# Re-segmentation of the routed-expert work from four segments to five, with new start steps for expert tiles and a new timetable for the output chunks

A Trainium2 kernel in raw Bass, reviewed for correctness before it was run.

## The reference

~~~python
import numpy as np
import jax
import jax.numpy as jnp
def _softmax(x, axis=-1):
    return jax.nn.softmax(x, axis=axis)
def _gelu(x):
    return jax.nn.gelu(x, approximate=True)
def _silu(x):
    return jax.nn.silu(x)
def _sigmoid(x):
    return jax.nn.sigmoid(x)
def _layernorm(x, axis=-1, eps=1e-05):
    m = jnp.mean(x, axis=axis, keepdims=True)
    v = jnp.var(x, axis=axis, keepdims=True)
    return (x - m) / jnp.sqrt(v + eps)
def _scatter_add(tgt, idx, src, axis=0):
    return tgt.at[idx].add(src)
def _segment_sum(src, seg, n):
    return jax.ops.segment_sum(src, seg, n)
kernel_name = 'mk_cond_resid_d2_seqx_r4_dc1de0'
def setup_inputs(seed: int=0):
    np.random.seed(seed)
    _w = jnp.asarray
    def _rec_inputs():
        import jax
        import jax.numpy as jnp
        _rk = jax.random.key(seed)
        x = -0.0002928 + 1 * jax.random.normal(jax.random.fold_in(_rk, 1), (16, 256, 256), jnp.float32)
        _lenS = 256 - jax.random.randint(jax.random.fold_in(_rk, 7), (16,), 0, max(1, 256 // 4) + 1, jnp.int32)
        _lenS2 = 256 - jax.random.randint(jax.random.fold_in(_rk, 8), (16,), 0, max(1, 256 // 4) + 1, jnp.int32)
        cond_64 = -0.0184271 + 1.00439 * jax.random.normal(jax.random.fold_in(_rk, 12), (16, 64), jnp.float32)
        _validS = jnp.arange(256)[None, :] < _lenS[:, None]
        _validS2 = jnp.arange(256)[None, :] < _lenS2[:, None]
        _causal = jnp.tril(jnp.ones((256, 256), dtype=bool))
        mask_BxS_bf1 = jnp.ones((16, 256), dtype=bool)
        return (x, cond_64, mask_BxS_bf1)
    x, cond_64, mask_BxS_bf1 = _rec_inputs()
    def _L0_cond_setup():
        import jax, jax.numpy as jnp
        import numpy as np
        DIM = 256
        HEADS = 16
        DIM_HEAD = 64
        SCALE = 8.0
        def ln(x, g, eps=1e-05):
            mean = x.mean(axis=-1, keepdims=True)
            var = ((x - mean) ** 2).mean(axis=-1, keepdims=True)
            return (x - mean) * jax.lax.rsqrt(var + eps) * g
        def l2norm(t):
            n = jnp.maximum(jnp.linalg.norm(t, axis=-1, keepdims=True), 1e-12)
            return t / n
        def rel_pos_bias(n, w0, b0, g0, w1, b1, g1, w2, b2, dtype):
            pos = jnp.arange(-n + 1, n, dtype=dtype)[:, None]
            h = jax.nn.silu(ln(pos @ w0 + b0, g0))
            h = jax.nn.silu(ln(h @ w1 + b1, g1))
            h = h @ w2 + b2
            i = jnp.arange(n)
            idx = i[:, None] - i[None, :] + n - 1
            bias = h[idx]
            return jnp.transpose(bias, (2, 0, 1))
        key = jax.random.key(seed)
        ks = jax.random.split(key, 16)
        b, n = (2, 512)
        inner = HEADS * DIM_HEAD
        s = 0.02
        return {'x': jax.random.normal(ks[0], (b, n, DIM), jnp.float32), 'mask': jnp.ones((b, n), dtype=bool), 'g_norm': jnp.ones((DIM,), jnp.float32), 'Wq': jax.random.normal(ks[1], (DIM, inner), jnp.float32) * s, 'Wkv': jax.random.normal(ks[2], (DIM, 2 * DIM_HEAD), jnp.float32) * s, 'q_scale': jnp.ones((DIM_HEAD,), jnp.float32), 'k_scale': jnp.ones((DIM_HEAD,), jnp.float32), 'null_kv': jax.random.normal(ks[3], (2, DIM_HEAD), jnp.float32), 'null_attn_bias': jax.random.normal(ks[4], (HEADS,), jnp.float32), 'w0': jax.random.normal(ks[5], (1, DIM), jnp.float32) * s, 'b0': jnp.zeros((DIM,), jnp.float32), 'g0': jnp.ones((DIM,), jnp.float32), 'w1': jax.random.normal(ks[6], (DIM, DIM), jnp.float32) * s, 'b1': jnp.zeros((DIM,), jnp.float32), 'g1': jnp.ones((DIM,), jnp.float32), 'w2': jax.random.normal(ks[7], (DIM, HEADS), jnp.float32) * s, 'b2': jnp.zeros((HEADS,), jnp.float32), 'Wout': jax.random.normal(ks[8], (inner, DIM), jnp.float32) * s, 'g_out': jnp.ones((DIM,), jnp.float32)}
    _L0_cond_all = _L0_cond_setup()
    _L0_cond_in = {k: v for k, v in _L0_cond_all.items() if k in ('g_norm', 'Wq', 'Wkv', 'q_scale', 'k_scale', 'null_attn_bias', 'w0', 'b0', 'g0', 'w1', 'b1', 'g1', 'w2', 'b2', 'Wout', 'g_out')}
    del _L0_cond_all
    def _L1_cond_setup():
        import jax, jax.numpy as jnp
        import numpy as np
        B, S, H = (4, 512, 256)
        E = 8
        M = 128
        K = 2
        N_SHARED = 2
        SM = M * N_SHARED
        G = 64
        GE_TEMP = 1.0
        ALPHA = 0.001
        SEQ_AUX = True
        NORM_TOPK = True
        COS_TEMP = 0.78
        CONS_ALPHA = 0.01
        LEAKY_SLOPE = 0.01
        EPS_COS = 1e-08
        def _leaky(x):
            return jnp.where(x >= 0, x, LEAKY_SLOPE * x)
        def _moe_forward(hidden_states, g, wt, wg, w_gate, w_up, w_down, sw_gate, sw_up, sw_down):
            b, s, h = hidden_states.shape
            x = hidden_states.reshape(-1, h)
            T = x.shape[0]
            logits_h = x @ wt.T
            logits_g = g @ wg.T
            logits_g = jnp.repeat(logits_g, s, axis=0)
            logits = (logits_h + logits_g / GE_TEMP) / (1.0 + 1.0 / GE_TEMP)
            scores = jax.nn.softmax(logits, axis=-1)
            topk_w, topk_idx = jax.lax.top_k(scores, K)
            if K > 1 and NORM_TOPK:
                topk_w = topk_w / (topk_w.sum(-1, keepdims=True) + 1e-20)
            onehot = jax.nn.one_hot(topk_idx.reshape(b, s * K), E, dtype=jnp.float32)
            ce = onehot.sum(1) / (s * K / E)
            aux_loss = (ce * scores.reshape(b, s, E).mean(1)).sum(1).mean() * ALPHA
            gp = _leaky(jnp.einsum('th,ehm->etm', x, w_gate))
            up = jnp.einsum('th,ehm->etm', x, w_up)
            y_all = jnp.einsum('etm,emh->eth', gp * up, w_down)
            y_sel = y_all[topk_idx, jnp.arange(T)[:, None], :]
            y = (y_sel * topk_w[..., None]).sum(1).reshape(b, s, h)
            p = _leaky(hidden_states @ sw_gate) * (hidden_states @ sw_up) @ sw_down
            y = y + p
            num = jnp.sum(y * p, -1)
            den = jnp.maximum(jnp.linalg.norm(y, axis=-1), EPS_COS) * jnp.maximum(jnp.linalg.norm(p, axis=-1), EPS_COS)
            closs = CONS_ALPHA * jnp.mean(num / den / (1.0 + COS_TEMP))
            return (y, aux_loss + closs)
        key = jax.random.key(seed)
        ks = jax.random.split(key, 12)
        sh = 1.0 / np.sqrt(H)
        sm = 1.0 / np.sqrt(M)
        ssm = 1.0 / np.sqrt(SM)
        sg = 1.0 / np.sqrt(G)
        return {'hidden_states': jax.random.normal(ks[0], (B, S, H), jnp.float32), 'g': jax.random.normal(ks[1], (B, G), jnp.float32), 'wt': jax.random.uniform(ks[2], (E, H), jnp.float32, -sh, sh), 'wg': jax.random.uniform(ks[3], (E, G), jnp.float32, -sg, sg), 'w_gate': jax.random.uniform(ks[4], (E, H, M), jnp.float32, -sh, sh), 'w_up': jax.random.uniform(ks[5], (E, H, M), jnp.float32, -sh, sh), 'w_down': jax.random.uniform(ks[6], (E, M, H), jnp.float32, -sm, sm), 'sw_gate': jax.random.uniform(ks[7], (H, SM), jnp.float32, -sh, sh), 'sw_up': jax.random.uniform(ks[8], (H, SM), jnp.float32, -sh, sh), 'sw_down': jax.random.uniform(ks[9], (SM, H), jnp.float32, -ssm, ssm)}
    _L1_cond_all = _L1_cond_setup()
    _L1_cond_in = {k: v for k, v in _L1_cond_all.items() if k in ('wt', 'wg', 'w_gate', 'w_up', 'w_down', 'sw_gate', 'sw_up', 'sw_down')}
    del _L1_cond_all
    return {'x': x, 'cond_64': cond_64, 'mask_BxS_bf1': mask_BxS_bf1, 'L0_cond_g_norm': _L0_cond_in['g_norm'], 'L0_cond_Wq': _L0_cond_in['Wq'], 'L0_cond_Wkv': _L0_cond_in['Wkv'], 'L0_cond_q_scale': _L0_cond_in['q_scale'], 'L0_cond_k_scale': _L0_cond_in['k_scale'], 'L0_cond_null_attn_bias': _L0_cond_in['null_attn_bias'], 'L0_cond_w0': _L0_cond_in['w0'], 'L0_cond_b0': _L0_cond_in['b0'], 'L0_cond_g0': _L0_cond_in['g0'], 'L0_cond_w1': _L0_cond_in['w1'], 'L0_cond_b1': _L0_cond_in['b1'], 'L0_cond_g1': _L0_cond_in['g1'], 'L0_cond_w2': _L0_cond_in['w2'], 'L0_cond_b2': _L0_cond_in['b2'], 'L0_cond_Wout': _L0_cond_in['Wout'], 'L0_cond_g_out': _L0_cond_in['g_out'], 'L1_cond_wt': _L1_cond_in['wt'], 'L1_cond_wg': _L1_cond_in['wg'], 'L1_cond_w_gate': _L1_cond_in['w_gate'], 'L1_cond_w_up': _L1_cond_in['w_up'], 'L1_cond_w_down': _L1_cond_in['w_down'], 'L1_cond_sw_gate': _L1_cond_in['sw_gate'], 'L1_cond_sw_up': _L1_cond_in['sw_up'], 'L1_cond_sw_down': _L1_cond_in['sw_down']}
def reference(x, cond_64, mask_BxS_bf1, L0_cond_g_norm, L0_cond_Wq, L0_cond_Wkv, L0_cond_q_scale, L0_cond_k_scale, L0_cond_null_attn_bias, L0_cond_w0, L0_cond_b0, L0_cond_g0, L0_cond_w1, L0_cond_b1, L0_cond_g1, L0_cond_w2, L0_cond_b2, L0_cond_Wout, L0_cond_g_out, L1_cond_wt, L1_cond_wg, L1_cond_w_gate, L1_cond_w_up, L1_cond_w_down, L1_cond_sw_gate, L1_cond_sw_up, L1_cond_sw_down):
    import jax
    import jax.numpy as jnp
    def _L0_cond_ref(x, mask, g_norm, Wq, Wkv, q_scale, k_scale, null_kv, null_attn_bias, w0, b0, g0, w1, b1, g1, w2, b2, Wout, g_out):
        import jax, jax.numpy as jnp
        import numpy as np
        DIM = 256
        HEADS = 16
        DIM_HEAD = 64
        SCALE = 8.0
        def ln(x, g, eps=1e-05):
            mean = x.mean(axis=-1, keepdims=True)
            var = ((x - mean) ** 2).mean(axis=-1, keepdims=True)
            return (x - mean) * jax.lax.rsqrt(var + eps) * g
        def l2norm(t):
            n = jnp.maximum(jnp.linalg.norm(t, axis=-1, keepdims=True), 1e-12)
            return t / n
        def rel_pos_bias(n, w0, b0, g0, w1, b1, g1, w2, b2, dtype):
            pos = jnp.arange(-n + 1, n, dtype=dtype)[:, None]
            h = jax.nn.silu(ln(pos @ w0 + b0, g0))
            h = jax.nn.silu(ln(h @ w1 + b1, g1))
            h = h @ w2 + b2
            i = jnp.arange(n)
            idx = i[:, None] - i[None, :] + n - 1
            bias = h[idx]
            return jnp.transpose(bias, (2, 0, 1))
        b, n, _ = x.shape
        xn = ln(x, g_norm)
        q = (xn @ Wq).reshape(b, n, HEADS, DIM_HEAD).transpose(0, 2, 1, 3)
        kv = xn @ Wkv
        k, v = (kv[..., :DIM_HEAD], kv[..., DIM_HEAD:])
        nk = jnp.broadcast_to(null_kv[0], (b, 1, DIM_HEAD))
        nv = jnp.broadcast_to(null_kv[1], (b, 1, DIM_HEAD))
        k = jnp.concatenate([nk, k], axis=1)
        v = jnp.concatenate([nv, v], axis=1)
        q = l2norm(q) * q_scale
        k = l2norm(k) * k_scale
        sim = jnp.einsum('bhid,bjd->bhij', q, k) * SCALE
        bias = rel_pos_bias(n, w0, b0, g0, w1, b1, g1, w2, b2, q.dtype)
        null_bias = jnp.broadcast_to(null_attn_bias[:, None, None], (HEADS, n, 1))
        attn_bias = jnp.concatenate([null_bias, bias], axis=-1)
        sim = sim + attn_bias
        neg = -jnp.finfo(sim.dtype).max
        causal = jnp.triu(jnp.ones((n, n + 1), dtype=bool), k=2)
        sim = jnp.where(causal, neg, sim)
        m = jnp.pad(mask, ((0, 0), (1, 0)), constant_values=True)[:, None, None, :]
        sim = jnp.where(m, sim, neg)
        attn = jax.nn.softmax(sim, axis=-1)
        out = jnp.einsum('bhij,bjd->bhid', attn, v)
        out = out.transpose(0, 2, 1, 3).reshape(b, n, HEADS * DIM_HEAD)
        return ln(out @ Wout, g_out)
    def _L1_cond_ref(hidden_states, g, wt, wg, w_gate, w_up, w_down, sw_gate, sw_up, sw_down):
        import jax, jax.numpy as jnp
        import numpy as np
        B, S, H = (4, 512, 256)
        E = 8
        M = 128
        K = 2
        N_SHARED = 2
        SM = M * N_SHARED
        G = 64
        GE_TEMP = 1.0
        ALPHA = 0.001
        SEQ_AUX = True
        NORM_TOPK = True
        COS_TEMP = 0.78
        CONS_ALPHA = 0.01
        LEAKY_SLOPE = 0.01
        EPS_COS = 1e-08
        def _leaky(x):
            return jnp.where(x >= 0, x, LEAKY_SLOPE * x)
        def _moe_forward(hidden_states, g, wt, wg, w_gate, w_up, w_down, sw_gate, sw_up, sw_down):
            b, s, h = hidden_states.shape
            x = hidden_states.reshape(-1, h)
            T = x.shape[0]
            logits_h = x @ wt.T
            logits_g = g @ wg.T
            logits_g = jnp.repeat(logits_g, s, axis=0)
            logits = (logits_h + logits_g / GE_TEMP) / (1.0 + 1.0 / GE_TEMP)
            scores = jax.nn.softmax(logits, axis=-1)
            topk_w, topk_idx = jax.lax.top_k(scores, K)
            if K > 1 and NORM_TOPK:
                topk_w = topk_w / (topk_w.sum(-1, keepdims=True) + 1e-20)
            onehot = jax.nn.one_hot(topk_idx.reshape(b, s * K), E, dtype=jnp.float32)
            ce = onehot.sum(1) / (s * K / E)
            aux_loss = (ce * scores.reshape(b, s, E).mean(1)).sum(1).mean() * ALPHA
            gp = _leaky(jnp.einsum('th,ehm->etm', x, w_gate))
            up = jnp.einsum('th,ehm->etm', x, w_up)
            y_all = jnp.einsum('etm,emh->eth', gp * up, w_down)
            y_sel = y_all[topk_idx, jnp.arange(T)[:, None], :]
            y = (y_sel * topk_w[..., None]).sum(1).reshape(b, s, h)
            p = _leaky(hidden_states @ sw_gate) * (hidden_states @ sw_up) @ sw_down
            y = y + p
            num = jnp.sum(y * p, -1)
            den = jnp.maximum(jnp.linalg.norm(y, axis=-1), EPS_COS) * jnp.maximum(jnp.linalg.norm(p, axis=-1), EPS_COS)
            closs = CONS_ALPHA * jnp.mean(num / den / (1.0 + COS_TEMP))
            return (y, aux_loss + closs)
        y, _ = _moe_forward(hidden_states, g, wt, wg, w_gate, w_up, w_down, sw_gate, sw_up, sw_down)
        return y
    x = x + _L0_cond_ref(x, mask_BxS_bf1, L0_cond_g_norm, L0_cond_Wq, L0_cond_Wkv, L0_cond_q_scale, L0_cond_k_scale, cond_64, L0_cond_null_attn_bias, L0_cond_w0, L0_cond_b0, L0_cond_g0, L0_cond_w1, L0_cond_b1, L0_cond_g1, L0_cond_w2, L0_cond_b2, L0_cond_Wout, L0_cond_g_out)
    x = x + _L1_cond_ref(x, cond_64, L1_cond_wt, L1_cond_wg, L1_cond_w_gate, L1_cond_w_up, L1_cond_w_down, L1_cond_sw_gate, L1_cond_sw_up, L1_cond_sw_down)
    return x
_drawn_inputs = setup_inputs
def setup_inputs(seed=0):
    import zlib
    import numpy as np
    out = dict(_drawn_inputs(seed))
    spreads = {'L0_cond_g_norm': (1.0, 0.2),
     'L0_cond_q_scale': (1.0, 0.2),
     'L0_cond_k_scale': (1.0, 0.2),
     'L0_cond_b0': (0.0, 0.268),
     'L0_cond_g0': (1.0, 0.6),
     'L0_cond_b1': (0.0, 0.332),
     'L0_cond_g1': (1.0, 0.6),
     'L0_cond_b2': (0.0, 0.429),
     'L0_cond_g_out': (1.0, 0.2)}
    factors = {}
    for name, (base, spread) in spreads.items():
        noise = np.random.default_rng([zlib.crc32(name.encode()), seed]).standard_normal(out[name].shape)
        drawn = base * np.exp(spread * noise) if base else spread * noise
        out[name] = jnp.asarray(drawn.astype(out[name].dtype))
    for name, factor in factors.items():
        out[name] = (out[name] * factor).astype(out[name].dtype)
    return out
~~~

## The kernel before

This version passed the check below.

Parts that the change does not touch are left out, as marked.

~~~python
from contextlib import ExitStack
import numpy as np
import concourse.bass as bass
from concourse import mybir
ALU = mybir.AluOpType
ACT = mybir.ActivationFunctionType
AX = mybir.AxisListType.X
F32 = mybir.dt.float32
BF16 = mybir.dt.bfloat16
F32R = mybir.dt.float32r
U8 = mybir.dt.uint8
U32 = mybir.dt.uint32
I32 = mybir.dt.int32
P = 128
B, N, D = 16, 256, 256
HEADS, DH = 16, 64
PAIRS = HEADS // 2
KC = D // P
E, SHARED = 8, 2
BLOCKS = E + SHARED
COND = 64
NULL_ROWS = 64
TOK = 512
TILES = TOK // P
BB = TOK // N
ROUNDS = B * N // TOK
GROUPS = 4
STEPS = 4
ALL = GROUPS * STEPS
GH = 2 * STEPS
KVN = 2 * DH + HEADS
LN_EPS = 1e-5
BIG = 1e30
LEAKY = 0.01
SEG_LEN = (2, 3, 2, 1)
SEGS = len(SEG_LEN)
SEG_FIRST = tuple(sum(SEG_LEN[:s]) for s in range(SEGS))
SEG_LAST = tuple(sum(SEG_LEN[:s + 1]) - 1 for s in range(SEGS))
SEG_OF = tuple(s for s in range(SEGS) for _ in range(SEG_LEN[s]))
MOST = max(SEG_LEN)
EDGES = MOST * TILES
SEG_TILES = tuple(2 * n * TILES + E - 1 for n in SEG_LEN)
UNIT0 = tuple(sum(SEG_TILES[:s]) for s in range(SEGS + 1))
ROOM = tuple(n * TOK + P for n in SEG_LEN)
ROWS = tuple(E * n + P for n in ROOM)
UNITS = UNIT0[-1]
UNIT_SEG = tuple(s for s in range(SEGS) for _ in range(SEG_TILES[s]))
X_RING, G_RING, D_RING, C_RING, C_TAIL = 3, 3, 4, 2, 5
POOL_TILES = 1
TURN_LAG = 3
VALUE_LAG = 5
NORM_AT = 8
UNITS_AT = {0: (4, 5), 2: (6, 7)}
TAIL = ROUNDS
STARTS = {2: range(12, 16), 3: range(1, 16), 4: range(1, 5), 5: range(12, 16), 6: range(1, 16), 7: range(1, 16)}
UNIT_AT = {}
for _r, _steps in STARTS.items():
    for _n in _steps:
        UNIT_AT[_r, _n] = len(UNIT_AT)
IN_LOOP = len(UNIT_AT)
for _n in range(UNITS - IN_LOOP):
    UNIT_AT[TAIL, _n] = IN_LOOP + _n
START = {_u: _at for _at, _u in UNIT_AT.items()}
TAIL_STEPS = UNITS - IN_LOOP + 6
GATE_LAG, HIDE_LAG, TURN_HE_LAG, DOWN_LAG, TAKE_LAG = 1, 2, 3, 4, 5
RANK_AT, SCATTER_AT, TABLE_AT, TABLE_PARTS = 1, 5, 3, 9
CHUNKS = {(5, 2 * _c + 1): _c for _c in range(8)}
CHUNKS.update({(TAIL, 2 * _c + (2 if _c > 11 else 0)): 8 + _c for _c in range(18)})
STORE_LAG = 4
TAIL_RANK, TAIL_SCATTER, TAIL_TABLE, TAIL_STORE_BASE = 3, 7, 5, 3
EARLY = 8
def slot(c):
    return c % C_RING if c < EARLY else C_RING + (c - EARLY) % C_TAIL
def uses(c):
    return sum(1 for b in range(c) if slot(b) == slot(c))
def former(c):
    return max((b for b in range(c) if slot(b) == slot(c)), default=-1)
def started(r, n, lag):
    return sum(1 for (a, b) in UNIT_AT if (a, b + lag) <= (r, n))
def copies(r, n):
    at = set(UNIT_AT) | {(a, b + TURN_HE_LAG) for (a, b) in UNIT_AT}
    return sum(1 for one in at if one <= (r, n))
def products(te, dst, a, b, start, stop):
    (a_hi, a_lo), (b_hi, b_lo) = a, b
    te.matmul(dst, a_hi, b_hi, start=start, stop=False)
    te.matmul(dst, a_lo, b_hi, start=False, stop=False)
    return te.matmul(dst, a_hi, b_lo, start=False, stop=stop)
class Events:
    def __init__(self, sem, per, base=0):
        self.sem, self.per, self.base = sem, per, base
    def at(self, r, c):
        return r * self.per + (c + self.base)
def need(eng, ev, r, c):
    value = ev.at(r, c)
    if isinstance(value, int) and value <= ev.base:
        return
    eng.wait_ge(ev.sem, value)
def stand(eng, waited):
    eng.sem_inc(waited, 1)
class Chain:
    def __init__(self, ev):
        self.ev, self.r, self.c = ev, 0, 0
    def start(self, r):
        self.r, self.c = r, 0
    def link(self, eng, ins):
        self.c += 1
        assert self.c <= self.ev.per
        ins.then_inc(self.ev.sem, 1)
        eng.wait_ge(self.ev.sem, self.ev.at(self.r, self.c))
    def hold(self, eng):
        if self.c:
            eng.wait_ge(self.ev.sem, self.ev.at(self.r, self.c))
    def mark(self, ins):
        self.c += 1
        assert self.c <= self.ev.per
        ins.then_inc(self.ev.sem, 1)
    def end(self):
        assert self.c == self.ev.per, (self.c, self.ev.per)
def attention_moe(nc, x, condT, condR, mask, wq, wkv, wout, wgu, wdown, wt, wgT, gnorm,
                  rows, smalls, w1, w2, out):
    xg = [nc.dram_tensor(f"xg{i}", (ROWS[i], D), F32, kind="Internal") for i in range(SEGS)]
    zeros = nc.dram_tensor("zeros", (P, D), F32, kind="Internal")
    yg = [nc.dram_tensor(f"yg{i}", (SEG_TILES[i] * P, D), F32, kind="Internal") for i in range(SEGS)]
    base = nc.dram_tensor("base", (ROUNDS, P, TILES, D), F32, kind="Internal")
    bscr = nc.dram_tensor("bscr", (HEADS, 2 * N), F32, kind="Internal")
    bscr2 = nc.dram_tensor("bscr2", (P, HEADS, N), F32, kind="Internal")
    x_t = x.rearrange("(r t p) d -> r p t d", t=TILES, p=P)
    out_t = out.rearrange("(r t p) d -> r p t d", t=TILES, p=P)
    with ExitStack() as ctx:
        def sb(name, shape, dt=F32):
            return ctx.enter_context(nc.sbuf_tensor(name, shape, dt))
        def ps(name, shape):
            return ctx.enter_context(nc.psum_tensor(name, shape, F32))
        def events(name, per, base=0):
            return Events(ctx.enter_context(nc.semaphore(name)), per, base)
        PARTS = ("hi", "lo")
        Wall = [sb(f"Wall_{part}", [P, KC, E + KVN + HEADS * DH], F32R) for part in PARTS]
        KV0, Q0 = E, E + KVN
        Wout = [sb(f"Wout_{part}", [P, PAIRS, D], F32R) for part in PARTS]
        Wd = sb("Wd", [P, SHARED, D])
        bias = sb("bias", [P, HEADS, N])
        null_bias = sb("null_bias", [P, HEADS])
        Unull = sb("Unull", [P, D])
        cond_logits = sb("cond_logits", [P, B, E])
        gout = sb("gout", [P, D])
        qk_scale = sb("qk_scale", [P, DH])
        ident = sb("ident", [P, P])
        ones_bf = sb("ones_bf", [P, P], BF16)
        neghalf = sb("neghalf", [P, HEADS])
        iota8 = sb("iota8", [P, E])
        earlier_bf = sb("earlier_bf", [P, P], BF16)
        xin = sb("xin", [P, TILES, D])
        xnT = [sb(f"xnT_{part}", [P, KC, TOK], F32R) for part in PARTS]
        kvs = sb("kvs", [P, TILES, KVN])
        kd = sb("kd", [P, TILES, 2, DH])
        KB = [sb(f"KB_{part}", [P, BB, 2, N], F32R) for part in PARTS]
        MK = sb("MK", [P, TOK], BF16)
        mask8 = sb("mask8", [1, TOK], U8)
        T_SIZE = 2 * GH * (N + 1 + P + 1)
        work = sb("work", [P, T_SIZE])
        T1_SIZE = GH * (N + 1)
        qs = [work[:, a:a + HEADS * DH] for a in (0, HEADS * DH, T1_SIZE, T1_SIZE + HEADS * DH)]
        sq = work[:, 2 * GH * (N + 1):2 * GH * (N + 1) + HEADS * DH]
        qT = [sb(f"qT_{part}", [P, PAIRS, TOK], F32R) for part in PARTS]
        null_s = sb("null_s", [P, TILES, HEADS])
        T1 = [work[:, i * GH * (N + 1):(i + 1) * GH * (N + 1)].rearrange("p (h j) -> p h j", h=GH)
              for i in range(2)]
        T0 = [work[:, 2 * GH * (N + 1) + i * GH * (P + 1):2 * GH * (N + 1) + (i + 1) * GH * (P + 1)]
              .rearrange("p (h j) -> p h j", h=GH) for i in range(2)]
        low = [sb(f"low{i}", [P, 2, GH]) for i in range(2)]
        den = [sb(f"den{i}", [P, 2, GH]) for i in range(2)]
        rden = [sb(f"rden{i}", [P, 2, GH]) for i in range(2)]
        PT = [sb(f"PTs{i}", [P, 2, 3 * P]) for i in range(2)]
        PNT = sb("PNT", [P, TOK])
        stats = sb("stats", [P, TILES, 6])
        mv = sb("mv", [P, TILES, 2])
        ve = sb("ve", [P, TILES])
        rstd = sb("rstd", [P, TILES])
        stats2 = sb("stats2", [P, TILES, 6])
        mv2 = sb("mv2", [P, TILES, 2])
        ve2 = sb("ve2", [P, TILES])
        rstd2 = sb("rstd2", [P, TILES])
        ksq = sb("ksq", [P, TILES, DH])
        kss = sb("kss", [P, TILES])
        rk = sb("rk", [P, TILES])
        kn = sb("kn", [P, TILES, DH])
        qss = sb("qss", [P, TILES, HEADS])
        rq = sb("rq", [P, TILES, HEADS])
        x1 = sb("x1", [P, TILES, D])
        x1T = [sb(f"x1T_{part}", [P, KC, TOK], F32R) for part in PARTS]
        Wgu = sb("Wgu", [P, SHARED, 2, 2, KC, P], F32R)
        leaky = sb("leaky", [P, 2, TOK])
        xb = leaky[:, :, :].rearrange("p a (b d) -> p (a b) d", d=D)
        H = sb("H", [P, SHARED, TOK])
        xres = H[:, :, :].rearrange("p k (a d) -> p (k a) d", d=D)
        We = sb("We", [P, G_RING, 2, KC, P])
        Wde = sb("Wde", [P, D_RING, D])
        xe = sb("xe", [P, X_RING, D])
        turned_e = sb("turned_e", [P, 2, 3 * P])
        he = sb("he", [P, 2, P])
        ye = sb("ye", [P, 2, D])
        cb = sb("cb", [P, C_RING, 3, D])
        routing = sb("routing", [P, 6, TILES, E])
        lg, lgc, lex, score, top = (routing[:, i] for i in range(5))
        topi = routing[:, 5].bitcast(U32)
        lgx = sb("lgx", [P, TILES])
        lsum = sb("lsum", [P, TILES])
        lrec = sb("lrec", [P, TILES])
        ohs = routing[:, :, :, :].rearrange("p a t e -> p (a t) e")
        tcmp = routing[:, :, :, :].rearrange("p a t e -> p (a t e)")
        topf = sb("topf", [P, TILES, 2])
        oh = sb("oh", [P, MOST, 2, TILES, E])
        sel_bf = sb("sel_bf", [P, TILES, E], BF16)
        tsum = sb("tsum", [P, TILES])
        trec = sb("trec", [P, TILES])
        w12 = sb("w12", [P, ROUNDS, TILES, 2])
        cnt = sb("cnt", [P, ROUNDS, E])
        cnt0 = sb("cnt0", [P, SEGS, E])
        rank = sb("rank", [P, TILES, E])
        hit = sb("hit", [P, 2, TILES, E])
        posf = sb("posf", [P, MOST, 2, TILES])
        pos = sb("pos", [P, ROUNDS, 2, TILES], U32)
        there = sb("there", [P, MOST * 2 * TILES])
        back = sb("back", [P, ROUNDS, 2, TILES], U32)
        tau = sb("tau", [P, max(SEG_TILES)])
        edge = sb("edge", [P, EDGES])
        upto = sb("upto", [P, E, E])
        trel = sb("trel", [P, E])
        tnum = sb("tnum", [P, E])
        tcum = sb("tcum", [P, E])
        tbase = sb("tbase", [P, E])
        tgap = sb("tgap", [1, E])
        tin, tstep = (buf[0:1].rearrange("p t d -> p (t d)")[:, 0:max(SEG_TILES) * E]
                      .rearrange("p (u e) -> p u e", e=E) for buf in (ksq, kn))
        texp = sb("texp", [1, max(SEG_TILES)])
        trow = sb("trow", [1, max(SEG_TILES)])
        fill = sb("fill", [1, SEGS, E], I32)
        table = sb("table", [1, 2, UNITS], I32)
        flatb = bias[:, :, :].rearrange("p h j -> p (h j)")
        flatH = H[:, :, :].rearrange("p b t -> p (b t)")
        rows_b = flatb[:, 0:5 * D].rearrange("p (n d) -> p n d", n=5)
        w1s = flatb[:, 1280:1792].rearrange("p (c d) -> p c d", c=KC)
        ph = flatb[:, 1792:2304].rearrange("p (t d) -> p t d", t=2)
        pe = flatb[:, 2304:2816].rearrange("p (t d) -> p t d", t=2)
        phT = flatb[:, 2816:3328].rearrange("p (c n) -> p c n", c=KC)
        smalls_b = flatb[:, 3328:3584]
        w2s = flatb[:, 3584:3616].rearrange("p (c h) -> p c h", c=KC)
        misc = flatH[:, 0:512]
        vn_flat = flatH[:, 512:512 + PAIRS * NULL_ROWS]
        vn_cols = vn_flat.rearrange("p (q m) -> p q m", q=PAIRS)
        relbuf = leaky[0:HEADS, 1, :]
        vnull = misc[:, 0:1]
        gn = misc[:, 1:3]
        offset = misc[:, 3:5]
        pst = misc[:, 8:20].rearrange("p (t s) -> p t s", t=2)
        pmv = misc[:, 20:24].rearrange("p (t s) -> p t s", t=2)
        pve = misc[:, 24:26]
        prs = misc[:, 26:28]
        nss = misc[:, 28:29]
        nrs = misc[:, 29:30]
        knull = misc[:, 32:96]
        relb = misc[:, 96:128].rearrange("p (t h) -> p t h", t=2)
        wnull = misc[:, 128:160]
        ones64 = misc[0:COND, 160:288]
        condx = misc[0:COND, 288:416].rearrange("p (b e) -> p b e", b=B)
        condTs = misc[0:COND, 416:432]
        wgTs = misc[0:COND, 432:440]
        knsq = misc[:, 440:441]
        cb_tail = bias[:, :, :].rearrange("p h j -> p (h j)")[:, 0:C_TAIL * 3 * D] \
            .rearrange("p (c k d) -> p c k d", c=C_TAIL, k=3)
        chunk_buf = [cb[:, i] for i in range(C_RING)] + [cb_tail[:, i] for i in range(C_TAIL)]
# ... lines 272 to 288 left out
        def gate_bank(k, alone):
            return psT[:, k % 2, :] if alone else psG[:]
        def up_bank(k, alone):
            return psS[:, k % 2, :] if alone else psG[:]
        def turn_bank(r):
            return psT[:, 0, :] if r == TAIL else psY[:, 1, :]
        def work_bank(r, n):
            return psS[:, n % 2, :] if r == TAIL else (psG[:], psY[:, 0, :])[n % 2]
        def q_bank(n):
            return banks4[n if n < 4 else n % 2]
        ld_rows = events("ld_rows", 0)
        ld_q = events("ld_q", 0)
# ... lines 301 to 405 left out
        waited = ctx.enter_context(nc.semaphore("waited"))
        waited_sp = ctx.enter_context(nc.semaphore("waited_sp"))
        PRE_SMALL = 16 * 11
        PRE_P = 9
        FIRST_V = 13 + SEGS
        V_VAR0, V_CX, V_NSS, V_SILU0, V_ACT0, V_HT0 = (FIRST_V + n for n in (7, 14, 17, 20, 24, 25))
        V_VAR1, V_SILU1, V_ACT1, V_HT1, V_REL, V_RB = (FIRST_V + n for n in (36, 39, 42, 47, 51, 52))
        V_ALL = V_RB
# ... lines 414 to 421 left out
        def _(sp):
# ... lines 423 to 443 left out
            def load_residual(r):
                if r == 0:
                    need(sp, parts_done, 0, SHARED)
                else:
                    need(sp, ysum, r - 1, TILES)
                stand(sp, waited_sp)
# ... lines 450 to 491 left out
            def load_base(c):
                m, t = c // TILES, c % TILES
                if uses(c):
                    need(sp, out_in[slot(c)], 0, 16 * uses(c))
                    stand(sp, waited_sp)
                if c == EARLY:
                    need(sp, s0_read, ROUNDS - 1, ALL)
                    stand(sp, waited_sp)
# ... lines 500 to 507 left out
            def serve(r, n):
# ... lines 509 to 514 left out
                if (r, n - TAKE_LAG) in UNIT_AT:
                    store_tile(UNIT_AT[r, n - TAKE_LAG])
                if (r, n - STORE_LAG) in CHUNKS:
                    store(CHUNKS[r, n - STORE_LAG])
                if (r, n) in CHUNKS:
                    load_base(CHUNKS[r, n])
            sp.dma_start(Wq_in, wq).then_inc(ld_q.sem, 16)
            load_norm_x(0)
# ... lines 523 to 553 left out
            for n in range(-2, TAIL_STEPS):
                if n == TAIL_STORE_BASE:
                    store_base(ROUNDS - 1)
                if n == TAIL_TABLE + TABLE_PARTS - 2:
                    fill_ends(SEGS - 1)
                serve(TAIL, n)
            for c in range(len(CHUNKS), ROUNDS * TILES + C_TAIL - 1):
                if c - C_TAIL + 1 >= len(CHUNKS):
                    store(c - C_TAIL + 1)
                if c < ROUNDS * TILES:
# ... lines 564 to 567 left out
        def _(pool):
# ... lines 569 to 593 left out
            def attention(r, moe, following):
# ... lines 595 to 601 left out
                for n in range(ALL):
# ... lines 603 to 611 left out
                    if moe is not None and 0 <= n - SCATTER_AT < TILES:
                        scatter(moe, n - SCATTER_AT)
                    if (r, n) in CHUNKS:
                        gather(CHUNKS[r, n])
                for t in range(TILES):
                    need(pool, y_var, r, t + 1)
# ... lines 618 to 625 left out
            def gather(c):
                m, t = c // TILES, c % TILES
                if m in SEG_FIRST and t == 0:
                    total = UNIT0[SEG_OF[m] + 1]
                    for i in range(2):
                        need(pool, ye_out[i], 0, 16 * len(range(i, total, 2)))
                if c == EARLY:
                    need(pool, s0_read, ROUNDS - 1, ALL)
                need(pool, combined, 0, former(c) + 1)
# ... lines 635 to 641 left out
            for r in range(1, ROUNDS):
                attention(r, r - 1, r + 1 if r + 1 < ROUNDS else None)
            for n in range(TAIL_STEPS):
                if n == TAIL_SCATTER:
                    for t in range(TILES):
                        scatter(ROUNDS - 1, t)
                if (TAIL, n) in CHUNKS:
                    gather(CHUNKS[TAIL, n])
            for c in range(len(CHUNKS), ROUNDS * TILES):
                gather(c)
        @block.scalar
        def _(act):
# ... lines 654 to 681 left out
            def attention(r, moe, following):
                if moe is not None:
                    route(moe)
                for t in range(TILES):
                    if t >= 2 and moe is not None:
                        take_gate(moe, t - 2)
                    src = (psT if t % 2 == 0 else psS)[:, :, :].rearrange("p a c -> p (a c)")
                    need(act, q_ps, r, t + 1)
                    need(act, qss_done, r, t)
# ... lines 691 to 754 left out
            def copy_turned(r, n):
                rows_at, hidden_at = UNIT_AT.get((r, n)), UNIT_AT.get((r, n - TURN_HE_LAG))
                a, b = 0 if rows_at is not None else KC * P, KC * P if hidden_at is None else 3 * P
                if a == b:
                    return
# ... lines 760 to 786 left out
            for r in range(1, ROUNDS):
                attention(r, r - 1, r + 1 if r + 1 < ROUNDS else None)
            route(ROUNDS - 1)
            softmax(ROUNDS - 1)
            for k in range(SHARED):
                take_gate(ROUNDS - 1, k, True)
            for n in range(TAIL_STEPS):
                if (TAIL, n - TAKE_LAG) in UNIT_AT:
                    take_tile(UNIT_AT[TAIL, n - TAKE_LAG])
                if (TAIL, n - HIDE_LAG) in UNIT_AT:
                    take_expert_gate(UNIT_AT[TAIL, n - HIDE_LAG])
                copy_turned(TAIL, n)
        @block.vector
        def _(dve):
# ... lines 801 to 878 left out
            for layer in range(2):
# ... lines 880 to 893 left out
                if layer == 0:
                    null_key()
                else:
                    for t in range(TILES):
                        norm_stats(0, t)
# ... lines 899 to 908 left out
                if layer == 0:
                    null_columns()
                else:
                    others()
                    for t in range(TILES):
                        norm_x(0, t)
                dve.wait_ge(pre_t.sem, (2, 6)[layer])
                if layer == 0:
                    pre(dve.tensor_tensor(ph, psT[:, 0, :].rearrange("p (t d) -> p t d", t=2),
                                          rows_b[:, 3, :].unsqueeze(1).to_broadcast([P, 2, D]), ALU.add))
                else:
                    pre(dve.tensor_tensor(relb, psT[:, 1, 0:32].rearrange("p (t h) -> p t h", t=2),
                                          b2_b.unsqueeze(1).to_broadcast([P, 2, HEADS]), ALU.add))
# ... lines 922 to 934 left out
            def attention(r, moe, following):
# ... lines 936 to 987 left out
                for n in range(ALL + VALUE_LAG):
# ... lines 989 to 996 left out
                    hide_tile(r, n)
                    if (r, n - 2) in CHUNKS:
                        combine(CHUNKS[r, n - 2])
                    if n == 3:
                        null_parts(r, ch, 1)
# ... lines 1002 to 1157 left out
            def positions(m, part):
                s = SEG_OF[m]
                i = m - SEG_FIRST[s]
                ch = vchain["pos"]
                before = cnt0[:, s, :] if i == 0 else cnt[:, m - 1, :]
                if part == 0:
                    ch.start(m)
# ... lines 1165 to 1178 left out
            def tile_table(s, part):
                ch = vchain["table"]
                last, J, T = SEG_LAST[s], SEG_LEN[s] * TILES, SEG_TILES[s]
                n = SEG_LEN[s] * 2 * TILES
                over = tcmp[:, 0:E * J].rearrange("p (e j) -> p e j", e=E)
                below = tcmp[:, 0:E * E].rearrange("p (a b) -> p a b", a=E)
# ... lines 1185 to 1219 left out
                if part == 7:
                    ch.hold(dve)
                    ch.link(dve, dve.tensor_tensor(
                        ohs[:, 0:n, :], oh[:, 0:SEG_LEN[s]].rearrange("p r s t e -> p (r s t) e"),
                        tbase[:].unsqueeze(1).to_broadcast([P, n, E]), ALU.mult))
                    ch.mark(dve.tensor_reduce(there[:, 0:n], ohs[:, 0:n, :], AX, ALU.add))
                if part == 8:
                    ch.hold(dve)
                    ch.mark(dve.tensor_tensor(
                        back[:, SEG_FIRST[s]:last + 1].rearrange("p r s t -> p (r s t)"), there[:, 0:n],
                        posf[:, 0:SEG_LEN[s]].rearrange("p r s t -> p (r s t)"), ALU.add))
                    ch.end()
            def hide_tile(r, n):
# ... lines 1233 to 1272 left out
            for r in range(1, ROUNDS):
                attention(r, r - 1, r + 1 if r + 1 < ROUNDS else None)
            m = ROUNDS - 1
            x1_parts(m)
# ... lines 1277 to 1281 left out
            for n in range(TAIL_STEPS):
                hide_tile(TAIL, n)
                if n == 0:
                    router_best(m)
# ... lines 1286 to 1292 left out
                if 0 <= n - TAIL_TABLE < TABLE_PARTS:
                    tile_table(SEGS - 1, n - TAIL_TABLE)
                if (TAIL, n - 2) in CHUNKS:
                    combine(CHUNKS[TAIL, n - 2])
            for c in range(len(CHUNKS), ROUNDS * TILES):
                combine(c)
        @block.tensor
        def _(te):
# ... lines 1301 to 1345 left out
            def q_half(t, half):
                bank = psT if t % 2 == 0 else psS
                for c in range(KC):
                    mm = products(te, bank[:, half, :], [part[:, c, t * P:(t + 1) * P] for part in xnT],
# ... lines 1350 to 1356 left out
            def turn_q(r, n):
                t, half = n // 2, n % 2
                if t < POOL_TILES:
                    need(te, qn_pool, r, t + 1)
                else:
                    need(te, qn_done, r, t + 1 - POOL_TILES)
                if n < 4:
                    need(te, qs_done, r, 3 + n // 2)
                else:
                    need(te, qT_v, r, n - 3 if n < 6 else n - 1)
                for q in range(4):
                    mm = te.transpose(q_bank(n)[:, q * P:(q + 1) * P],
# ... lines 1369 to 1591 left out
            for r in range(1, ROUNDS):
                attention(r, r - 1, r + 1 if r + 1 < ROUNDS else None)
            m = ROUNDS - 1
            turn_x1(m)
# ... lines 1596 to 1601 left out
            for n in range(TAIL_STEPS):
                expert(TAIL, n)
                if n == TAIL_RANK:
                    ranks(m)
def kernel(**a):
# ... lines 1607 to 1638 left out
    for name, v in arrays.items():
        v = np.ascontiguousarray(v)
        feeds["in_" + name] = v
        args.append(nc.dram_tensor("in_" + name, v.shape, mybir.dt.from_np(v.dtype), kind="ExternalInput").ap())
    out = nc.dram_tensor("out", (B * N, D), F32, kind="ExternalOutput").ap()
# ... lines 1644 to 1647 left out
~~~

## The change

The change splits the eight rounds into segments of 1, 2, 2, 2 and 1 rounds instead of 2, 3, 2 and 1, so that expert tiles can begin in round 1, as soon as round 0 is routed. `STARTS` spreads 65 of the now 99 tiles over rounds 1 to 7, leaving 34 for the tail instead of 35. Output chunks of the first two segments are gathered, combined and stored during rounds 3 and 6 through the two-slot ring. That puts twelve chunks out before the tail instead of eight, and `EARLY` moves to 12 accordingly.

~~~diff
--- before.py
+++ after.py
@@ -31,9 +31,9 @@
 KVN = 2 * DH + HEADS
 LN_EPS = 1e-5
 BIG = 1e30
 LEAKY = 0.01
-SEG_LEN = (2, 3, 2, 1)
+SEG_LEN = (1, 2, 2, 2, 1)
 SEGS = len(SEG_LEN)
 SEG_FIRST = tuple(sum(SEG_LEN[:s]) for s in range(SEGS))
 SEG_LAST = tuple(sum(SEG_LEN[:s + 1]) - 1 for s in range(SEGS))
 SEG_OF = tuple(s for s in range(SEGS) for _ in range(SEG_LEN[s]))
@@ -51,9 +51,10 @@
 VALUE_LAG = 5
 NORM_AT = 8
 UNITS_AT = {0: (4, 5), 2: (6, 7)}
 TAIL = ROUNDS
-STARTS = {2: range(12, 16), 3: range(1, 16), 4: range(1, 5), 5: range(12, 16), 6: range(1, 16), 7: range(1, 16)}
+STARTS = {1: range(12, 16), 2: range(1, 12), 3: range(12, 16), 4: range(1, 16),
+          5: (*range(1, 5), *range(12, 16)), 6: range(1, 16), 7: (*range(1, 5), *range(12, 16))}
 UNIT_AT = {}
 for _r, _steps in STARTS.items():
     for _n in _steps:
         UNIT_AT[_r, _n] = len(UNIT_AT)
@@ -63,13 +64,14 @@
 START = {_u: _at for _at, _u in UNIT_AT.items()}
 TAIL_STEPS = UNITS - IN_LOOP + 6
 GATE_LAG, HIDE_LAG, TURN_HE_LAG, DOWN_LAG, TAKE_LAG = 1, 2, 3, 4, 5
 RANK_AT, SCATTER_AT, TABLE_AT, TABLE_PARTS = 1, 5, 3, 9
-CHUNKS = {(5, 2 * _c + 1): _c for _c in range(8)}
-CHUNKS.update({(TAIL, 2 * _c + (2 if _c > 11 else 0)): 8 + _c for _c in range(18)})
+CHUNKS = {(3, 2 * _c + 1): _c for _c in range(4)}
+CHUNKS.update({(6, 2 * _c + 1): 4 + _c for _c in range(8)})
+CHUNKS.update({(TAIL, 2 * _c + (10 if _c > 7 else 0)): 12 + _c for _c in range(14)})
 STORE_LAG = 4
 TAIL_RANK, TAIL_SCATTER, TAIL_TABLE, TAIL_STORE_BASE = 3, 7, 5, 3
-EARLY = 8
+EARLY = 12
 def slot(c):
     return c % C_RING if c < EARLY else C_RING + (c - EARLY) % C_TAIL
 def uses(c):
     return sum(1 for b in range(c) if slot(b) == slot(c))
~~~

## The check

The check is the build for the chip, then a run in the instruction-level simulator with its race detector on. The run must end, and the outputs must be finite and agree with the reference within bounds. The ways it can end:

A. it passes
B. a data race: two accesses to the same memory (SBUF, PSUM or DRAM) that nothing orders, a PSUM bank conflict among them
C. a semaphore race: a wait that different increments can meet, or an increment or clear that is not ordered with a wait and can change what the wait sees
D. deadlock or hang: instructions wait on each other for ever, whether the build finds the cycle, the simulator stops, or the run times out
E. NaN or inf turns up in an output or on the way
F. wrong values: finite, but they differ from the reference by more than the check allows
G. a read of memory that was never written or still holds another tile's data, or an access out of bounds
H. the build refuses the kernel: no space, an operand or instruction that the hardware rules do not allow, or a check of the builder such as low-precision accumulation
I. the chip stops the program with an error

## The review, before the run

**Sizes.** `SEG_TILES` becomes (15, 23, 23, 23, 15), `UNIT0` is (0, 15, 38, 61, 84, 99) and `UNITS` is 99. `MOST` falls from 3 to 2, so `oh`, `tau`, `edge` and `there` shrink. `ohs` needs 16 of its 24 rows, and `tin` needs 184 of the 256 floats in `ksq`. SBUF use does not grow noticeably. `FIRST_V = 13 + SEGS` follows the segment count.

**Starts against tables.** The starts per round are 4, 11, 4, 15, 8, 15 and 8, so `IN_LOOP` is 65.
- Segment 0 (round 0) has its table in round 1, steps 3 to 11, and starts at (1, 12). Its 15 tiles end with the start at (2, 11).
- Segment 1 takes (3, 12) to (5, 4), which is 23 tiles. Segment 2 takes (5, 12) to (7, 4), also 23.
- Segment 3 starts at (7, 12), after its table in round 7.
- Segment 4 starts at tail step 84 − 65 = 19, after the tail table at steps 5 to 13.

No tile starts before its table.

**Gathers against expert stores.** `gather` waits `need(pool, ye_out[i], 0, 16 * len(range(i, total, 2)))`. Segment 0's last take is at (2, 16), before the chunk at (3, 1). Segment 1's is at (5, 9), before (6, 1). Segment 3's is at tail step 23, before step 26. Stores of the next segment may already be counted on `ye_out` at (6, 1). The old schedule had the same overlap at tail step 0, where tiles 54 to 56 had gone out, so that pattern has already passed.

**Chunk ring inside the rounds.** Chunks 0 to 11 use `c % C_RING`. In `serve`, the store at `n - STORE_LAG` precedes the load at `n`, so chunk 2's load at (3, 5) follows store(0). Chunk 4 in round 6 waits for 32 on slot 0, which chunks 0 and 2 supply. The latest in-round store is at step 19 and the latest combine at step 17, the same offsets as in the old round 5.

**Bias reused as `cb_tail`.** Chunk 12 is the first to use it, at tail step 0. Both SP and Pool wait `s0_read, ROUNDS - 1, ALL` at `c == EARLY`. This is safe.

**Tail timetable: least trust.** `TAIL_STEPS = UNITS - IN_LOOP + 6` was 92 − 57 + 6 = 41. It is now 99 − 65 + 6 = 40.

The last tail chunk is `_c = 13`, which is chunk 25 at step 2·13 + 10 = 36. Its gather is at 36 and its combine at 38, both inside the loop. Its store is due when `(r, n - STORE_LAG) in CHUNKS`, so at n = 40. SP runs `for n in range(-2, TAIL_STEPS)`, whose last n is now 39. In the old version chunk 25 was also at step 36, and n = 40 was the last trip.

The closing loop does not pick it up. It starts at `len(CHUNKS)` = 26 and stores only if `c - C_TAIL + 1 >= len(CHUNKS)`, so it begins with store(26). No visible line issues store(25).

The missing store also starves a wait. `slot(c)` gives slot 5 to chunks 15, 20, 25 and 30. In the closing loop at c = 30, `load_base(30)` has `uses(30)` = 3 and executes `need(sp, out_in[slot(c)], 0, 16 * uses(c))`, a wait for 48. Only store(15) and store(20) have gone to that slot, so the semaphore stays at 32.

SP is in order, so it stops there, and stores 27 to 31 are never issued. DVE then waits in `combine(30)` for a base row that never arrives. This is the unsatisfiable semaphore wait that the Trainium skill's page "Debugging Trainium Hangs" lists first among kernel-level causes. The missing store also leaves 128 output rows unwritten, but the wait comes first.

**Remaining doubt.** The bodies of `store`, `store_base` and `fill_ends` are not shown. An ordering that relied on the later first segment, such as the `zeros` write before the first `fill_ends` in round 1, could be reported earlier. The numerics are unchanged.

Chances: A 3%, B 4%, C 3%, D 83%, E 1%, F 2%, G 2%, H 2%, I 0%.

Forecast: D

## The result

The version deadlocked.

~~~text
DeadlockException: Deadlock detected!
simulate(): machine quiescent with 5 timeline(s) still parked — deadlock:
  core 0 I-14960: parked on SemWait { wait: SyncWait { sync_type: semaphore, id: 142, ant_name: Some("cb_in5"), wait_mode: sem_ge_imm, wait_value: Some(64), wait_reg: None }, receive_overhead_ns: 11 }
  core 0 I-22756: parked on SemWait { wait: SyncWait { sync_type: semaphore, id: 97, ant_name: Some("barrier_Pool_Activation_PE_DVE_SP_release"), wait_mode: sem_ge_imm, wait_value: Some(1), wait_reg: None }, receive_overhead_ns: 4 }
  core 0 I-22758: parked on SemWait { wait: SyncWait { sync_type: semaphore, id: 97, ant_name: Some("barrier_Pool_Activation_PE_DVE_SP_release"), wait_mode: sem_ge_imm, wait_value: Some(1), wait_reg: None }, receive_overhead_ns: 12 }
  core 0 I-22764: parked on SemWait { wait: SyncWait { sync_type: semaphore, id: 96, ant_name: Some("barrier_Pool_Activation_PE_DVE_SP_gather"), wait_mode: sem_ge_imm, wait_value: Some(4), wait_reg: None }, receive_overhead_ns: 8 }
  core 0 I-6034: parked on SemWait { wait: SyncWait { sync_type: semaphore, id: 156, ant_name: Some("out_in5"), wait_mode: sem_ge_imm, wait_value: Some(48), wait_reg: None }, receive_overhead_ns: 0 }
  Core 0: SP waits for an instruction of its own.
  Core 0: SP is stuck at I-6034 (EventSemaphore, just before kernel.py:504): out_in5 (Sem156) is 32 and must be >= 48. SP I-6054 (DMACopy, kernel.py:509) would add 16, but comes 13 instructions after this wait, on the same engine.
  Core 0: PE is stuck at I-22758 (EventSemaphore, just after kernel.py:1548): barrier_Pool_Activation_PE_DVE_SP_release (Sem97) is 0 and must be >= 1. PL I-22765 (EventSemaphore) would add 4, but comes 1 instruction after I-22764, where PL is stuck.
  Core 0: ACT is stuck at I-22756 (EventSemaphore, just after kernel.py:780): barrier_Pool_Activation_PE_DVE_SP_release (Sem97) is 0 and must be >= 1. PL I-22765 (EventSemaphore) would add 4, but comes 1 instruction after I-22764, where PL is stuck.
  Core 0: DVE is stuck at I-14960 (EventSemaphore, just before kernel.py:1249): cb_in5 (Sem142) is 48 and must be >= 64. SP I-6037 (DMACopy, kernel.py:504) would add 16, but comes 2 instructions after I-6034, where SP is stuck.
  Core 0: PL is stuck at I-22764 (EventSemaphore, just after kernel.py:638): barrier_Pool_Activation_PE_DVE_SP_gather (Sem96) is 2 and must be >= 4. SP I-22761 (Drain) would add 1, but comes 20 instructions after I-6034, where SP is stuck; 1 more instruction would add to it.
~~~

## The repair

A later version passed the same check. Against the failing version:

~~~diff
--- before.py
+++ after.py
@@ -61,19 +61,19 @@
 IN_LOOP = len(UNIT_AT)
 for _n in range(UNITS - IN_LOOP):
     UNIT_AT[TAIL, _n] = IN_LOOP + _n
 START = {_u: _at for _at, _u in UNIT_AT.items()}
 TAIL_STEPS = UNITS - IN_LOOP + 6
 GATE_LAG, HIDE_LAG, TURN_HE_LAG, DOWN_LAG, TAKE_LAG = 1, 2, 3, 4, 5
 RANK_AT, SCATTER_AT, TABLE_AT, TABLE_PARTS = 1, 5, 3, 9
 CHUNKS = {(3, 2 * _c + 1): _c for _c in range(4)}
 CHUNKS.update({(6, 2 * _c + 1): 4 + _c for _c in range(8)})
-CHUNKS.update({(TAIL, 2 * _c + (10 if _c > 7 else 0)): 12 + _c for _c in range(14)})
+CHUNKS.update({(TAIL, 2 * _c + (10 if _c > 7 else 0)): 12 + _c for _c in range(13)})
 STORE_LAG = 4
 TAIL_RANK, TAIL_SCATTER, TAIL_TABLE, TAIL_STORE_BASE = 3, 7, 5, 3
 EARLY = 12
 def slot(c):
     return c % C_RING if c < EARLY else C_RING + (c - EARLY) % C_TAIL
 def uses(c):
     return sum(1 for b in range(c) if slot(b) == slot(c))
 def former(c):
     return max((b for b in range(c) if slot(b) == slot(c)), default=-1)
~~~

## Why

The deadlock is one output store that no loop issues. Three facts produce it together.

**The tail became one trip shorter.** `TAIL_STEPS = UNITS - IN_LOOP + 6` was 92 − 57 + 6 = 41. With the new `SEG_LEN` and `STARTS` it is 99 − 65 + 6 = 40. SP runs `for n in range(-2, TAIL_STEPS)`, so its last trip goes from n = 40 to n = 39.

**The last listed chunk did not move.** The new timetable ends at `_c = 13`, which is chunk 25 at step 2·13 + 10 = 36. The old one ended at `_c = 17`, also chunk 25, at step 2·17 + 2 = 36. The store falls due when `(r, n - STORE_LAG) in CHUNKS`, at n = 40. That was the last trip before; now it does not exist.

**The closing loop skips it.** It starts at `len(CHUNKS)` = 26. It stores only under `if c - C_TAIL + 1 >= len(CHUNKS)`, so its first store is store(26), at c = 30. It takes every listed chunk to be stored already.

With `EARLY = 12`, `slot(c)` puts chunks 15, 20, 25 and 30 in slot 5. In the closing loop, at c = 30, SP issues store(26) and then enters `load_base(30)`. There `uses(30)` is 3, so `need(sp, out_in[slot(c)], 0, 16 * uses(c))` waits for 48. Only store(15) and store(20) have run, giving 32. This is the message "out_in5 (Sem156) is 32 and must be >= 48".

The one increment still to come is I-6054, 13 instructions later on SP itself. In code order the next store to slot 5 is store(30), at c = 34. If a store is one wait and one DMA, counting on from the wait in `load_base(30)` gives exactly 13. Four uses of the slot should add 64 in all; the program holds only 48.

DVE is downstream. Its closing loop reaches `combine(30)`, which needs the base row that `load_base(30)` would bring. The message shows cb_in5 at 48 against 64, that is, chunks 15, 20 and 25 loaded, with I-6037 two instructions behind SP's wait. Pool, PE and ACT have come to the final barrier, where Pool counts 2 of 4 arrivals; SP and DVE are the two engines still short of it.

**The repair** shortens the tail timetable from `range(14)` to `range(13)`. The last listed chunk is now 24, at step 34, and its store falls at n = 38, inside the loop. `len(CHUNKS)` becomes 25, so the closing loops of SP, Pool and DVE take over chunk 25. SP issues store(25) at c = 29, one trip before `load_base(30)` waits for 48. The later waits also hold: `load_base(31)`, on slot 6, needs store(16), store(21) and store(26), and store(26) is issued at c = 30.

This is a cure. The wait is unchanged, and the missing store now exists. The segments, `STARTS` and `EARLY` were left as they were, and that version passed, so none of them needed to change.

The bodies of `store` and `combine` are not printed. Lines 504 and 509 of the failing file are lines 502 and 507 of the earlier one, inside the gap after `load_base`. Assigning I-6054 to store(30) and I-14960 to `combine(30)` therefore rests on the counts above.

## On a chip

Yes. The program holds too few increments of `out_in5` ahead of SP's wait, whatever the timing, so SP would wait for ever on a chip too. This rests on the code's counts and on the Trainium skill's "Debugging Trainium Hangs", which names unsatisfiable semaphore waits as a cause of kernel hangs; it was not run on a chip.

## The review in hindsight

The review was right in letter and in cause. The deciding step was to recompute `TAIL_STEPS` from the new counts and set it against the last store: "Its store is due when `(r, n - STORE_LAG) in CHUNKS`, so at n = 40. SP runs `for n in range(-2, TAIL_STEPS)`, whose last n is now 39."

It then checked whether the closing loop would pick the chunk up, and found that it begins with store(26). Counting the uses of slot 5 turned a missing output into a stuck wait, with the exact values 32 and 48 that the tool reported. It also placed DVE in `combine(30)`. Working out both consequences, unwritten rows and a starved wait, and asking which comes first is what separated D from the wrong-result letters.

## What to carry to other kernels

When a pipelined loop's trip count is computed from other tables, recompute it after every change to those tables. Check that the last entry's step plus its longest lag still falls inside the loop. Where a closing loop takes over from a length such as `len(CHUNKS)`, check each lagged action at the seam, because a lagged store can belong to neither loop. For each reused slot, compare the total increments in the program with the largest wait, and check that enough of them precede that wait.
